# A change to a kernel

A Trainium2 kernel in raw Bass. Each change is traced through the code before it is run; then its result is given, and at the end why.

## The inputs

The reference program's inputs, by name, type and shape:

~~~text
r_gnn_feature: float32 [512, 128]
ids: int32 [512, 33]
tbl_0: float32 [12500, 128]
tbl_1: float32 [1000, 128]
tbl_2: float32 [1000, 128]
tbl_3: float32 [12500, 128]
tbl_4: float32 [1000, 128]
tbl_5: float32 [12500, 128]
tbl_6: float32 [1000, 128]
tbl_7: float32 [1000, 128]
tbl_8: float32 [1250, 128]
tbl_9: float32 [125000, 128]
tbl_10: float32 [1250, 128]
tbl_11: float32 [12500, 128]
tbl_12: float32 [1000, 128]
tbl_13: float32 [1000, 128]
tbl_14: float32 [1000, 128]
tbl_15: float32 [12500, 128]
tbl_16: float32 [12500, 128]
tbl_17: float32 [1000, 128]
tbl_18: float32 [1250, 128]
tbl_19: float32 [1000, 128]
tbl_20: float32 [1250, 128]
tbl_21: float32 [1250, 128]
tbl_22: float32 [1250, 128]
tbl_23: float32 [1250, 128]
tbl_24: float32 [1250, 128]
tbl_25: float32 [12500, 128]
tbl_26: float32 [12500, 128]
tbl_27: float32 [1250, 128]
tbl_28: float32 [1250, 128]
tbl_29: float32 [1250, 128]
tbl_30: float32 [1250, 128]
tbl_31: float32 [1250, 128]
tbl_32: float32 [1000, 128]
W_top1: float32 [384, 512]
b_top1: float32 [512]
W_top2: float32 [512, 256]
b_top2: float32 [256]
W_top3: float32 [256, 1]
L0_rec_attn_W: float32 [128, 128]
L0_rec_attn_b: float32 [128]
~~~

## The kernel

This version passes the check below. Parts that the changes do not touch are left out, as marked.

~~~python
from contextlib import ExitStack
import concourse.bass as bass
from concourse import mybir
F32 = mybir.dt.float32
I32 = mybir.dt.int32
ALU = mybir.AluOpType
ACT = mybir.ActivationFunctionType
AX = mybir.AxisListType
P = 128
FIELDS = 33
HOPS = FIELDS // 2
WIDE = FIELDS + HOPS
PAIRS = FIELDS * HOPS
CUT = HOPS * HOPS
HALVES = ((0, CUT), (CUT, PAIRS))
BATCH = 512
TILES = BATCH // P
QUADS = 4
STEPS = P // QUADS
SIDE = FIELDS - 1
BAND = SIDE * WIDE
GROUP = P // SIDE
GPB = 3
ROWS = GROUP * GPB
POOLS = P // ROWS
LEFT_GROUPS = P // GROUP - POOLS * GPB
LEFT = LEFT_GROUPS * GROUP
POOL_N = POOLS + 1
CHUNK = 4
CHUNKS = FIELDS // CHUNK + 1
BANKF = 512
SCALE = 100.0
POOL_AT = 8
TRANS_AT = 20
MLP1_AT, MLP2_AT = 29, 31
MLP3_AT = 1
LAST = TILES - 1
L_POOL_AT = 25
STAGE_M = (0, 18, 28, STEPS)
L_BATCHES = STAGE_M[1] * QUADS // ROWS
TAIL_ROW = ROWS * L_BATCHES
TAIL_GROUPS = (P - TAIL_ROW) // GROUP
TAIL_POOLS = -(-TAIL_GROUPS // GPB)
EARLY_GROUPS = (STAGE_M[2] * QUADS - TAIL_ROW) // GROUP
TAIL_BEFORE = 2
MLP_CUT = TAIL_ROW + TAIL_BEFORE * ROWS
MLP_PARTS = ((0, 0, P), (2, 0, P), (3, 0, MLP_CUT), (1, 0, P), (3, MLP_CUT, P))
T0, T2, T3A, T1, T3B = range(len(MLP_PARTS))
LAG = 2
EARLY_STEPS = 6
BLOCK_I = CHUNK
BLOCKS = HOPS // BLOCK_I
BLOCK = BLOCK_I * HOPS
UNIT_STEPS = 2
UNIT = UNIT_STEPS * QUADS * BLOCK
UNITS = EARLY_STEPS // UNIT_STEPS
EARLY_UNITS = BLOCKS * UNITS
H1, H2 = 512, 256
K1, C1, C2 = 3, H1 // P, H2 // P
def flat(tensor_ap, offset, dims):
    return bass.AP(tensor=tensor_ap.tensor, offset=offset, ap=dims)
def build(nc, gnn, ids, tables, w_top1, b_top1, w_top2, b_top2, w_top3, attn_w, attn_b, out):
    fields_dram = nc.dram_tensor("fields_scratch", (BATCH * SIDE, P), F32, kind="Internal").ap()
    band_dram = nc.dram_tensor("band_scratch", (P, BAND), F32, kind="Internal").ap()
    with ExitStack() as ctx:
        def sb(name, shape, dtype=F32):
            return ctx.enter_context(nc.sbuf_tensor(name, shape, dtype))
        def sem(name):
            return ctx.enter_context(nc.semaphore(name))
# ... lines 70 to 86 left out
        zeros = sb("zeros", [P, BAND])
        rows = sb("rows", [P, 2, GPB, P])
        band = sb("band", [P, 2, GPB, GROUP, WIDE])
        pooled = sb("pooled", [P, ROWS * FIELDS])
        tail_rows = sb("tail_rows", [P, TAIL_GROUPS, P])
        tail_band = sb("tail_band", [P, TAIL_GROUPS, GROUP, WIDE])
        attn_out = sb("attn_out", [P, TILES, P])
        w1 = sb("w1", [P, K1, H1])
        w2 = sb("w2", [P, C1, H2])
        w3 = sb("w3", [P, C2])
        b1 = sb("b1", [P, C1])
        b2 = sb("b2", [P, C2])
        ab = sb("ab", [P, 1])
        h1_gnn = sb("h1_gnn", [P, C1, BATCH])
        h1_sum = sb("h1_sum", [P, C1, 2 * P])
        h1 = sb("h1", [P, C1, 2 * P])
        h2 = sb("h2", [P, C2, 2 * P])
        y = sb("y", [1, BATCH])
        x_ps = ctx.enter_context(nc.psum_tensor("x_ps", [P, 4, BANKF], F32))
        s_ps = ctx.enter_context(nc.psum_tensor("s_ps", [P, 2, BANKF], F32))
        m_ps = ctx.enter_context(nc.psum_tensor("m_ps", [P, 2, BANKF], F32))
        ids_loaded = sem("ids_loaded")
        gnn_loaded = sem("gnn_loaded")
# ... lines 110 to 123 left out
        turn_copied = sem("turn_copied")
# ... lines 125 to 143 left out
        layer2_done = sem("layer2_done")
        layer3_done = sem("layer3_done")
        h1_ready = sem("h1_ready")
        h2_ready = sem("h2_ready")
        y_ready = sem("y_ready")
# ... lines 149 to 154 left out
        h1_summed = sem("h1_summed")
# ... lines 156 to 160 left out
        all_scores = flat(s_ps[:, :, :], score_at[0], [[2 * BANKF, P], [1, PAIRS]])
        gathered_per_tile = [16 * (FIELDS - CHUNK * (CHUNKS // 2)), 16 * CHUNK * (CHUNKS // 2)]
        stored_per_tile = 16 * (SIDE // CHUNK // 2)
        pool_per_batch = 16 * (1 + GROUP)
        pool_per_tile = [pool_per_batch * (POOLS // 2 + 1), pool_per_batch * (POOLS // 2)]
        bands_per_stage = 16 * 2 * QUADS
        def early_at(tensor, u):
            return tensor[:, 0 if 4 <= u < 8 else 1, u % 4, 0:UNIT]
        def x_bank(q, h, late):
            return q if late else 2 * (q % 2) + h
        def gathered_by(t, c):
            if c == CHUNKS - 1:
                return gathered_per_tile[0] * t
            return gathered_per_tile[c % 2] * (t - 1) + 16 * CHUNK * (c // 2 + 1)
        def pools_through(part):
            tile = MLP_PARTS[part][0]
            if tile < LAST:
                return POOL_N * (tile + 1)
            return POOL_N * LAST + L_BATCHES + (TAIL_BEFORE if part == T3A else TAIL_POOLS)
        def mlp_banks(part):
            if part == T0:
                return m_ps[:, 1, :], m_ps[:, 1, :], m_ps[:, 0, :]
            return x_ps[:, 3, :] if part in (T2, T3A) else m_ps[:, 1, :], s_ps[:, 0, :], s_ps[:, 1, :]
        def mlp_columns(part):
            t, b_start, b_end = MLP_PARTS[part]
            return slice(P, 2 * P) if part == T1 else slice(b_start, b_end)
        def issue_bands(queue, stage, m0, m1, main=range(QUADS), turned_around=range(QUADS), done=band_stored):
            queue.wait_ge(attn_ready, stage + 1)
            for q in main:
                queue.dma_start(flat(band_dram, (QUADS * m0 + q) * BAND + 1,
                                     [[QUADS * BAND, m1 - m0], [WIDE + 1, SIDE], [1, HOPS]]),
                                attn[32 * q + m0:32 * q + m1, 0:SIDE * HOPS].rearrange("b (i k) -> b i k", k=HOPS)
                                ).then_inc(done, 16)
            for q in turned_around:
                queue.dma_start(flat(band_dram, (QUADS * m0 + q) * BAND + SIDE,
                                     [[QUADS * BAND, m1 - m0], [WIDE, HOPS]]),
                                attn[32 * q + m0:32 * q + m1, SIDE * HOPS:PAIRS],
                                allow_slow_non_contiguous=True).then_inc(done, 16)
        def issue_tail_bands(queue, stage):
            if stage == 1:
                queue.wait_ge(band_stored, bands_per_stage * (LAST + 2))
            else:
                queue.wait_ge(band_stored, bands_per_stage * (LAST + 3) - 16 * 2)
                queue.wait_ge(last_turned_stored, 16 * 2)
            first, end = ((0, EARLY_GROUPS), (EARLY_GROUPS, TAIL_GROUPS))[stage - 1]
            for r in range(GROUP):
                queue.dma_start(tail_band[r * SIDE:(r + 1) * SIDE, first:end, r, :],
                                flat(band_dram, (TAIL_ROW + GROUP * first + r) * BAND,
                                     [[WIDE, SIDE], [GROUP * BAND, end - first], [1, WIDE]])
                                ).then_inc(tail_band_loaded[stage - 1], 16)
# ... lines 211 to 213 left out
        def _(sp):
# ... lines 215 to 222 left out
            def store_chunk(t, c, half, count):
                sp.wait_ge(gathered[half], count)
                sp.dma_start(
                    flat(fields_dram, t * P * SIDE * P + c * (CHUNK * P), [[SIDE * P, P], [1, CHUNK * P]]),
                    ring[:, half * CHUNK:half * CHUNK + CHUNK, :].rearrange("p f d -> p (f d)"),
                ).then_inc(stored[half], 16)
            def store_tile(t):
                with sp.Fori(0, CHUNKS // 2) as i:
                    for half in range(2):
                        store_chunk(t, 2 * i + half, half,
                                    gathered_per_tile[half] * (t - 1) + 16 * CHUNK + 16 * CHUNK * i)
            def store_bands(stage, m0, m1):
                issue_bands(sp, stage, m0, m1)
                sp.wait_ge(band_stored, bands_per_stage * (stage + 1))
            def fields_stored(t):
                if t == 0:
                    sp.wait_ge(first_stored, 16 * (SIDE // CHUNK))
                else:
                    for half in range(2):
                        sp.wait_ge(stored[half], stored_per_tile * t)
            def load_pool(t, slot, free_at, row, groups=GPB):
                if free_at is not None:
                    sp.wait_ge(pool_done, free_at)
                sp.dma_start(rows[:, slot, 0:groups, :],
                             flat(fields_dram, (t * P + row) * (SIDE * P),
                                  [[P, P], [GROUP * SIDE * P, groups], [1, P]])
                             ).then_inc(pool_loaded[slot], 16)
                for r in range(GROUP):
                    sp.dma_start(band[r * SIDE:(r + 1) * SIDE, slot, 0:groups, r, :],
                                 flat(band_dram, row * BAND + r * BAND,
                                      [[WIDE, SIDE], [GROUP * BAND, groups], [1, WIDE]])
                                 ).then_inc(pool_loaded[slot], 16)
            def pool_inputs(t):
                fields_stored(t)
                for k in range(2):
                    load_pool(t, k, POOL_N * t if t else None, ROWS * k)
                with sp.Fori(1, POOLS // 2) as i:
                    for slot in range(2):
                        load_pool(t, slot, 2 * i + (POOL_N * t + slot - 1), 2 * ROWS * i + ROWS * slot)
                load_pool(t, 0, POOL_N * t + POOLS - 1, POOLS * ROWS, LEFT_GROUPS)
                for slot in range(2):
                    sp.wait_ge(pool_loaded[slot], pool_per_tile[slot] * (t + 1))
# ... lines 265 to 283 left out
            issue_tail_bands(sp, 2)
            sp.wait_ge(y_ready, len(MLP_PARTS))
            sp.dma_start(out.rearrange("b o -> o b"), y[:, :]).then_inc(y_stored, 16)
            sp.wait_ge(y_stored, 16)
        @block.gpsimd
        def _(pool):
# ... lines 290 to 300 left out
            def gather_chunk(t, c):
                half = c % 2
                before = CHUNKS * t + (c - 1 if c == 0 else c - 2)
                if t > 1 or c >= 2:
                    pool.wait_ge(turned, before + 1)
                    pool.wait_ge(stored[half], stored_per_tile * (t - 1) + 16 * (c // 2))
                for j in range(min(CHUNK, FIELDS - CHUNK * c)):
                    field = CHUNK * c + j
                    pool.indirect_dma_start(
                        ring[:, half * CHUNK + j, :], None, tables[field],
                        bass.IndirectOffsetOnAxis(ap=idx[:, t, field:field + 1], axis=0),
                    ).then_inc(gathered[half], 16)
            def fold(view, done):
                pool.tensor_tensor(view[:, :, 0:HOPS], view[:, :, 0:HOPS], view[:, :, FIELDS:WIDE],
                                   ALU.add).then_inc(done, 1)
            def fold_batch(slot, loaded):
                pool.wait_ge(pool_loaded[slot], loaded)
                fold(band[:, slot, :, :, :].rearrange("p g r w -> p (g r) w"), folded)
            def fold_tile(t):
                with pool.Fori(0, POOLS // 2) as i:
                    for slot in range(2):
                        fold_batch(slot, pool_per_batch * i + (pool_per_tile[slot] * t + pool_per_batch))
                pool.wait_ge(pool_loaded[0], pool_per_tile[0] * (t + 1))
                fold(band[:, 0, 0:LEFT_GROUPS, :, :].rearrange("p g r w -> p (g r) w"), folded)
# ... lines 325 to 342 left out
        def _(pe):
            def pair_products(n, slot, first=False, late=False):
                for q in range(QUADS):
                    if q == 0:
                        pe.wait_ge(inner_ready, QUADS * n + QUADS)
                    for h in range(1 if late else 0, 2):
# ... lines 349 to 355 left out
                        pe.matmul(x_ps[:, x_bank(q, h, late), 0:hi - lo], attn_w_t[:, :],
                                  inner[:, slot, q, lo:hi], start=True, stop=True
                                  ).then_inc(x_ready, 2 if late else 1)
            def scores(n, slot, start=False, stop=False, reopened=False, late=False,
                       opened_early=False):
                pe.wait_ge(fm_ready, 2 * QUADS * n + 2 * QUADS)
                pe.wait_ge(col_ready, n + 1)
                for h in range(1 if late else 0, 2):
                    lo, hi = HALVES[h]
                    for q in range(QUADS):
                        mm = pe.matmul(s_ps[32 * q:32 * q + 32, h, score_at[h]:score_at[h] + hi - lo],
                                       gnn_col[:, slot, q, :], fm[:, slot, q, lo:hi],
                                       start=start, stop=stop, skip_group_check=reopened or (opened_early and h == 0))
                mm.then_inc(scores_done, 1)
            def turn_first(c):
                width = min(CHUNK, FIELDS - CHUNK * c)
                pe.wait_ge(first_gathered[c], 16 * width)
                if c >= 2:
                    pe.wait_ge(turn_copied, c - 1)
                for j in range(width):
                    mm = pe.transpose(m_ps[:, c % 2, j * P:(j + 1) * P], first_fields[:, CHUNK * c + j, :], ident[:, :])
                mm.then_inc(turned, 1)
            def open_early_scores():
                pe.wait_ge(cleared, 4)
                for q in range(QUADS):
                    pe.matmul(s_ps[32 * q:32 * q + 32, 0, score_at[0]:BANKF], zeros[:, 0:32], zeros[:, 0:CUT],
                              start=True, stop=True)
            def early_product(u):
                pe.wait_ge(early_inner, u + 1)
                if u < 4:
                    pe.wait_ge(gnn_layer_read, u + 1)
                else:
                    pe.wait_ge(early_fm, u - 3)
                pe.matmul(x_ps[:, u % 4, 0:UNIT], attn_w_t[:, :], early_at(inner, u),
                          start=True, stop=True).then_inc(early_x, 1)
            def early_scores(u):
                block, pair = u // UNITS, u % UNITS
                pe.wait_ge(early_fm, u + 1)
                at = score_at[0] + block * BLOCK
                for r in range(UNIT_STEPS):
                    for q in range(QUADS):
                        row = (r * QUADS + q) * BLOCK
                        mm = pe.matmul(s_ps[32 * q:32 * q + 32, 0, at:at + BLOCK],
                                       gnn_diag[:, UNIT_STEPS * pair + r, q, :], early_at(fm, u)[:, row:row + BLOCK],
                                       start=False, stop=True, skip_group_check=True)
                mm.then_inc(early_scored, 1)
            def turn_chunk(half, width, count, copied):
                pe.wait_ge(gathered[half], count)
                if copied is not None:
                    pe.wait_ge(turn_copied, copied)
                for j in range(width):
                    mm = pe.transpose(m_ps[:, half, j * P:(j + 1) * P], ring[:, half * CHUNK + j, :], ident[:, :])
                mm.then_inc(turned, 1)
            def pool_group(bank, g, fields, bands, done):
                mm = pe.matmul(bank[:, g * GROUP * FIELDS:(g + 1) * GROUP * FIELDS].rearrange("p (r w) -> p r w", w=FIELDS),
                               fields, bands[:, :, 0:FIELDS], start=True, stop=True)
                if done:
                    mm.then_inc(pool_done, 1)
            def pool_batch(ready, slot, read, groups=GPB):
                pe.wait_ge(folded, ready)
                if read is not None:
                    pe.wait_ge(pool_read, read)
                for g in range(groups):
                    pool_group(m_ps[:, slot, :], g, rows[:, slot, g, :], band[:, slot, g, :, :], g == groups - 1)
            def pool_first(t, k):
                if t == LAST:
                    pe.wait_ge(pool_read, POOL_N * LAST)
                elif t == 1:
                    if k == 0:
                        pe.wait_ge(y_ready, T0 + 1)
                    else:
                        pe.wait_ge(h2_ready, C2 * (T0 + 1))
                pool_batch(POOL_N * t + k + 1, k, None)
            def pool_left(t):
                pool_batch(POOL_N * (t + 1), 0, POOL_N * t + POOLS - 1, LEFT_GROUPS)
            def mlp_layer1(part):
                t, b_start, b_end = MLP_PARTS[part]
                pe.wait_ge(pool_summed, pools_through(part))
                if part == T0:
                    pe.wait_ge(turn_copied, CHUNKS * (T0 + 3) - 1)
                if part == T2:
                    pe.wait_ge(fm_ready, 2 * BATCH)
                if part == T1:
                    pe.wait_ge(pool_read, POOL_N * LAST + L_BATCHES)
                for c in range(C1):
                    mm = pe.matmul(mlp_banks(part)[0][:, c * P + b_start:c * P + b_end], w1[:, 1, c * P:(c + 1) * P],
                                   attn_out[:, t, b_start:b_end], start=True, stop=True)
                mm.then_inc(layer1_done, 1)
            def mlp_layer2(part):
                t, b_start, b_end = MLP_PARTS[part]
                pe.wait_ge(h1_ready, part + 1)
                if part == T2:
                    pe.wait_ge(exp_done, LAST + 3)
                for c in range(C2):
                    for k in range(C1):
                        mm = pe.matmul(mlp_banks(part)[1][:, c * P + b_start:c * P + b_end], w2[:, k, c * P:(c + 1) * P],
                                       h1[:, k, mlp_columns(part)], start=(k == 0), stop=(k == C1 - 1))
                mm.then_inc(layer2_done, 1)
            def mlp_layer3(part):
                t, b_start, b_end = MLP_PARTS[part]
                pe.wait_ge(h2_ready, C2 * (part + 1))
                if part > T2:
                    pe.wait_ge(y_ready, part)
                for k in range(C2):
                    mm = pe.matmul(mlp_banks(part)[2][0:1, b_start:b_end], w3[:, k:k + 1], h2[:, k, mlp_columns(part)],
                                   start=(k == 0), stop=(k == C2 - 1))
                mm.then_inc(layer3_done, 1)
            pe.wait_ge(ident_ready, 1)
            pe.wait_ge(gnn_loaded, 32)
            pe.transpose(m_ps[:, 0, 0:P], attn_w_nat[:, :], ident[:, :]).then_inc(setup_turned, 1)
            for t in range(TILES):
                mm = pe.transpose(m_ps[:, 1, t * P:(t + 1) * P], gnn_nat[:, t, :], ident[:, :])
            mm.then_inc(setup_turned, 1)
            pe.wait_ge(setup_copied, 2)
            for c in range(BLOCKS + 1):
# ... lines 471 to 474 left out
                for k in (0, 2):
                    mm = pe.matmul(x_ps[:, c - 1, :], w1[:, k, (c - 1) * P:c * P], gnn_t[:, :],
                                   start=(k == 0), stop=(k == 2))
                mm.then_inc(gnn_layer_done, 1)
                if c == BLOCKS - 1:
                    open_early_scores()
# ... lines 481 to 488 left out
            for t in range(TILES):
# ... lines 490 to 492 left out
                if t > 0:
                    scores(base - 1, 1, stop=True, opened_early=(t == 1))
                else:
                    early_scores(EARLY_UNITS - 1)
                pair_products(base + 1, 1, late=late)
                if t > 0:
                    pe.wait_ge(exp_done, t)
                scores(base, 0, start=True, late=late)
                if t == 2:
                    mlp_layer3(T0)
                for s in range(2, POOL_AT + 2):
                    late = t == 0 and s < EARLY_STEPS
                    late_before = t == 0 and s - 1 < EARLY_STEPS
                    pair_products(base + s, s % 2, late=late)
                    scores(base + s - 1, (s - 1) % 2, late=late_before, opened_early=t == 0 and not late_before)
                    if t > 0 and s >= POOL_AT:
                        pool_first(t - 1, s - POOL_AT)
                with pe.Fori(1, POOLS // 2) as i:
                    for j in range(2):
                        pair_products(2 * i + (base + POOL_AT + j), j)
                        scores(2 * i + (base + POOL_AT + j - 1), 1 - j, opened_early=(t == 0))
                        if t > 0:
                            pool_batch(2 * i + (POOL_N * (t - 1) + j + 1), j,
                                       2 * i + (POOL_N * (t - 1) + j - 1))
                if t == LAST:
                    break
# ... lines 519 to 523 left out
                for s in (TRANS_AT, TRANS_AT + 1):
# ... lines 525 to 527 left out
                    if t > 0:
                        pe.wait_ge(pool_read, POOL_N * t)
                    turn_chunk(c, CHUNK, gathered_by(t + 1, c), CHUNKS * (t + 1))
                with pe.Fori(1, CHUNKS // 2) as i:
                    for j in range(2):
                        pair_products(2 * i + (base + TRANS_AT + j), j)
                        scores(2 * i + (base + TRANS_AT + j - 1), 1 - j, opened_early=(t == 0))
                        turn_chunk(j, CHUNK, 16 * CHUNK * i + (gathered_per_tile[j] * t + 16 * CHUNK),
                                   2 * i + (CHUNKS * (t + 1) + j - 1))
                for s in range(28, STEPS):
                    pair_products(base + s, s % 2)
                    scores(base + s - 1, (s - 1) % 2, opened_early=(t == 0))
                    if s == 28:
                        turn_chunk(0, 1, gathered_by(t + 1, CHUNKS - 1), CHUNKS * (t + 1) + 7)
                    if t == 1 and s == MLP1_AT:
                        mlp_layer1(T0)
                    if t == 1 and s == MLP2_AT:
                        mlp_layer2(T0)
            base = STEPS * LAST
            def own_pool(k):
                if k < 2:
                    pool_first(LAST, k)
                else:
                    pool_batch(POOL_N * LAST + k + 1, k % 2, POOL_N * LAST + k - 1)
            for s in range(POOL_AT + POOLS, STEPS):
                pair_products(base + s, s % 2)
# ... lines 554 to 556 left out
                if s == POOL_AT + POOLS:
                    pool_left(LAST - 1)
                if L_POOL_AT <= s < L_POOL_AT + L_BATCHES:
                    own_pool(s - L_POOL_AT)
            scores(STEPS * TILES - 1, 1, stop=True, reopened=True)
            mlp_layer1(T2)
            pe.wait_ge(tail_rows_loaded, 16)
            for g in range(TAIL_GROUPS):
                k = g // GPB
                if g == 0:
                    pe.wait_ge(tail_band_folded, 1)
                if g == TAIL_BEFORE * GPB:
                    mlp_layer2(T2)
                if k == 3 and g % GPB == 0:
                    mlp_layer3(T2)
                    mlp_layer1(T3A)
                    mlp_layer1(T1)
                    mlp_layer2(T3A)
                if g == EARLY_GROUPS:
                    pe.wait_ge(tail_band_folded, 2)
                if k == TAIL_POOLS - 1:
                    pe.wait_ge(pool_read, POOL_N * LAST + L_BATCHES - 1)
                pool_group(tail_banks[k], g % GPB, tail_rows[:, g, :], tail_band[:, g, :, :],
                           g % GPB == GPB - 1 or g == TAIL_GROUPS - 1)
            mlp_layer3(T3A)
            mlp_layer2(T1)
            mlp_layer1(T3B)
            mlp_layer3(T1)
            mlp_layer2(T3B)
            mlp_layer3(T3B)
        @block.scalar
        def _(act):
            act.dma_start(ab[:, :], attn_b.rearrange("(p o) -> p o", o=1)).then_inc(biases_loaded, 16)
            act.dma_start(b1[:, :], b_top1.rearrange("(c p) -> p c", p=P),
                          allow_slow_non_contiguous=True).then_inc(biases_loaded, 16)
            act.dma_start(b2[:, :], b_top2.rearrange("(c p) -> p c", p=P),
                          allow_slow_non_contiguous=True).then_inc(biases_loaded, 16)
            act.wait_ge(ids_loaded, 16)
            act.dma_start(w1[:, :, :], w_top1.rearrange("(k p) n -> p k n", p=P)).then_inc(w1_loaded, 16)
            def relus(n, slot, first=False, stage=None, late=False):
                for q in range(QUADS):
                    if q == 0 and first:
                        act.wait_ge(early_scored, (8, EARLY_UNITS)[slot])
                    elif q == 0:
                        act.wait_ge(scores_done, n - 1)
                    for h in range(1 if late else 0, 2):
                        act.wait_ge(x_ready, 2 * QUADS * n + (2 * q + h + 1))
                        lo, hi = HALVES[h]
                        act.activation(fm[:, slot, q, lo:hi], x_ps[:, x_bank(q, h, late), 0:hi - lo],
                                       ACT.Relu, bias=ab[:, 0:1]).then_inc(fm_ready, 2 if late else 1)
                    if q == 0 and stage is not None:
                        exp_rows(stage)
            def exp_rows(stage):
                act.wait_ge(max_ready, stage + 1)
                if stage > 0:
                    act.wait_ge(attn_ready, stage)
                act.activation(exps[:, :], all_scores, ACT.Exp,
                               bias=neg_max[:, 0:1], accum_out=exp_sum[:, 0:1]).then_inc(exp_done, 1)
            def mlp_relu2(part):
                t, b_start, b_end = MLP_PARTS[part]
                act.wait_ge(layer2_done, part + 1)
                for c in range(C2):
                    act.activation(h2[:, c, mlp_columns(part)], mlp_banks(part)[1][:, c * P + b_start:c * P + b_end], ACT.Relu,
                                   bias=b2[:, c:c + 1]).then_inc(h2_ready, 1)
            def mlp_out(part):
                t, b_start, b_end = MLP_PARTS[part]
                act.wait_ge(layer3_done, part + 1)
                act.activation(y[0:1, t * P + b_start:t * P + b_end], mlp_banks(part)[2][0:1, b_start:b_end],
                               ACT.Copy).then_inc(y_ready, 1)
            act.wait_ge(biases_loaded, 48)
            for c in range(C1):
                act.wait_ge(gnn_layer_done, c + 1)
                act.activation(h1_gnn[:, c, :], x_ps[:, c, :], ACT.Identity,
                               bias=b1[:, c:c + 1]).then_inc(gnn_layer_read, 1)
            act.wait_ge(turned, C1 + 1)
            act.dma_start(w2[:, :, :], w_top2.rearrange("(k p) n -> p k n", p=P)).then_inc(w23_loaded, 16)
            act.dma_start(w3[:, :], w_top3.rearrange("(k p) o -> p (k o)", p=P),
                          allow_slow_non_contiguous=True).then_inc(w23_loaded, 16)
            for u in range(EARLY_UNITS):
                act.wait_ge(early_x, u + 1)
                if u >= 8:
                    act.wait_ge(early_scored, u - 7)
                act.activation(early_at(fm, u), x_ps[:, u % 4, 0:UNIT], ACT.Relu,
                               bias=ab[:, 0:1]).then_inc(early_fm, 1)
            for t in range(TILES):
                base = STEPS * t
                late = t == 0
                relus(base, 0, first=late, late=late)
                relus(base + 1, 1, first=late, late=late, stage=t - 1 if t > 0 else None)
                if t == 0:
                    for s in range(2, EARLY_STEPS):
                        relus(s, s % 2, late=True)
                if t == 2:
                    mlp_out(T0)
                with act.Fori(EARLY_STEPS // 2 if t == 0 else 1, 9 if t == LAST else 14) as i:
                    for j in range(2):
                        relus(2 * i + (base + j), j)
                for s in range(18 if t == LAST else 28, STEPS):
                    relus(base + s, s % 2,
                          stage=LAST + STAGE_M.index(s - 1) - 1 if t == LAST and s - 1 in STAGE_M else None)
                    if t == 1 and s == MLP2_AT:
                        mlp_relu2(T0)
            exp_rows(LAST + 2)
            for part in (T2, T3A, T1, T3B):
                mlp_relu2(part)
                mlp_out(part)
        @block.vector
        def _(dve):
            def product(n, slot, t, m, late=False):
                if late and m < 2:
                    dve.wait_ge(early_x, (8, EARLY_UNITS)[m])
                else:
                    dve.wait_ge(x_ready, 2 * QUADS * n - 2 * QUADS)
                e = e_t[t % 2][:, :, :]
                i0 = HOPS if late else 0
                at = m * (QUADS * WIDE) + i0
                dve.tensor_tensor(
                    inner[:, slot, :, i0 * HOPS:PAIRS].rearrange("p q (i k) -> p q i k", k=HOPS),
# ... lines 675 to 677 left out
            def early_unit(u):
                block, pair = u // UNITS, u % UNITS
                if u >= 8:
                    dve.wait_ge(early_x, u - 7)
                e = e_t[0][:, :, :]
                n_rows = UNIT_STEPS * QUADS
                at = pair * n_rows * WIDE + block * BLOCK_I
                dve.tensor_tensor(
                    early_at(inner, u).rearrange("p (r i k) -> p r i k", i=BLOCK_I, k=HOPS),
                    flat(e, at, [[P * WIDE, P], [WIDE, n_rows], [1, BLOCK_I], [0, HOPS]]),
                    flat(e, at + 1, [[P * WIDE, P], [WIDE, n_rows], [1, BLOCK_I], [1, HOPS]]),
                    ALU.mult).then_inc(early_inner, 1)
            def diagonals(t):
                dve.tensor_copy(flat(gnn_diag[:, :, :, :], 0,
                                     [[STEPS * QUADS * 32, P], [32, QUADS], [QUADS * 32 + 1, STEPS]]),
                                gnn_t[:, t * P:(t + 1) * P].rearrange("a (m q) -> a q m", q=QUADS)
                                ).then_inc(diag_ready, 1)
                dve.wait_ge(diag_ready, t + 1)
            def column(n, slot, m, first=False):
                if not first:
                    dve.wait_ge(scores_done, n - 1)
                dve.tensor_copy(gnn_col[:, slot, :, :],
                                flat(gnn_diag[:, :, :, :], m * (QUADS * 32), [[STEPS * QUADS * 32, P], [32, QUADS], [1, 32]])
                                ).then_inc(col_ready, 1)
            def copy_chunk(t, field, half, width, count, again):
                dve.wait_ge(turned, count)
                src = flat(m_ps[:, :, :], half * BANKF, [[2 * BANKF, P], [1, P], [P, width]])
                e = e_t[t % 2][:, :, :]
                cp = dve.tensor_copy(flat(e, field, [[P * WIDE, P], [WIDE, P], [1, width]]), src)
                if again:
                    cp = dve.tensor_copy(flat(e, field + FIELDS, [[P * WIDE, P], [WIDE, P], [1, width]]), src)
                cp.then_inc(turn_copied, 1)
            def pool_sum(t, count, bank, row, n_rows):
                dve.wait_ge(pool_done, count)
                sums = pooled[:, 0:n_rows * FIELDS].rearrange("p (r w) -> p r w", w=FIELDS)
                dve.tensor_tensor(sums, bank[:, 0:n_rows * FIELDS].rearrange("p (r w) -> p r w", w=FIELDS),
                                  flat(e_t[t % 2][:, :, :], row * WIDE, [[P * WIDE, P], [WIDE, n_rows], [1, FIELDS]]),
                                  ALU.mult).then_inc(pool_read, 1)
                dve.wait_ge(pool_read, count)
                dve.tensor_reduce(flat(attn_out[:, :, :], t * P + row, [[TILES * P, P], [1, n_rows]]),
                                  sums, AX.X, ALU.add).then_inc(pool_summed, 1)
                dve.wait_ge(pool_summed, count)
            def own_pool_sum(k):
                pool_sum(LAST, POOL_N * LAST + k + 1, m_ps[:, k % 2, :], ROWS * k, ROWS)
            def row_max(stage, steps):
                dve.wait_ge(scores_done, steps)
                if stage > 0:
                    dve.wait_ge(exp_done, stage)
                dve.tensor_reduce(neg_max[:, 0:1], all_scores, AX.X, ALU.max,
                                  negate=True).then_inc(max_ready, 1)
            def normalise(stage):
                dve.wait_ge(exp_done, stage + 1)
                dve.reciprocal(inv_sum[:, :], exp_sum[:, :]).then_inc(inv_ready, 1)
                dve.wait_ge(inv_ready, stage + 1)
                if stage > 0:
                    dve.wait_ge(band_stored, bands_per_stage * stage)
                dve.tensor_scalar(attn[:, :], exps[:, :], inv_sum[:, 0:1], SCALE, ALU.mult,
                                  ALU.mult).then_inc(attn_ready, 1)
            def mlp_relu1(part):
                t, b_start, b_end = MLP_PARTS[part]
                dve.wait_ge(layer1_done, part + 1)
                cols = mlp_columns(part)
                dve.tensor_tensor(h1_sum[:, :, cols], mlp_banks(part)[0].rearrange("p (c b) -> p c b", c=C1)[:, :, b_start:b_end],
                                  h1_gnn[:, :, t * P + b_start:t * P + b_end], ALU.add).then_inc(h1_summed, 1)
                dve.wait_ge(h1_summed, part + 1)
                dve.tensor_scalar(h1[:, :, cols], h1_sum[:, :, cols], 0.0, None, ALU.max).then_inc(h1_ready, 1)
            dve.wait_ge(setup_turned, 1)
            dve.tensor_copy(attn_w_t[:, :], m_ps[:, 0, 0:P]).then_inc(setup_copied, 1)
            dve.wait_ge(setup_turned, 2)
            dve.tensor_copy(gnn_t[:, :], m_ps[:, 1, :]).then_inc(setup_copied, 1)
            dve.memset(gnn_diag[:, :, :, :], 0.0).then_inc(cleared, 1)
            dve.memset(band[:, :, :, :, :], 0.0).then_inc(cleared, 1)
# ... lines 750 to 753 left out
            diagonals(0)
            for c in range(CHUNKS):
                copy_chunk(0, CHUNK * c, c % 2, min(CHUNK, FIELDS - CHUNK * c), c + 1, c < HOPS // CHUNK)
                if BLOCKS <= c < 2 * BLOCKS:
                    dve.wait_ge(turn_copied, c + 1)
                    for pair in range(UNITS):
                        early_unit((c - BLOCKS) * UNITS + pair)
            dve.wait_ge(gnn_layer_read, C1)
            for t in range(TILES):
                base = STEPS * t
                dve.wait_ge(turn_copied, CHUNKS * (t + 1))
                late = t == 0
                product(base, 0, t, 0, late=late)
# ... lines 767 to 796 left out
                if t == 0:
                    dve.wait_ge(first_stored, 16 * (SIDE // CHUNK))
                for first_chunk, last_chunk in ((0, HOPS // CHUNK), (HOPS // CHUNK, CHUNKS - 1)):
                    with dve.Fori(first_chunk // 2, last_chunk // 2) as i:
                        for j in range(2):
                            s0 = TRANS_AT + LAG + j
                            product(2 * i + (base + s0), j, t, 2 * i + s0)
                            column(2 * i + (base + s0), j, 2 * i + s0)
                            copy_chunk(t + 1, 2 * CHUNK * i + CHUNK * j, j, CHUNK,
                                       2 * i + (CHUNKS * (t + 1) + j + 1), first_chunk == 0)
                for s in (30, 31):
                    product(base + s, s % 2, t, s)
                    column(base + s, s % 2, s)
                    if s == 30:
                        copy_chunk(t + 1, FIELDS - 1, 0, 1, CHUNKS * (t + 2), False)
                    if t == 1 and s == MLP1_AT + LAG:
                        mlp_relu1(T0)
            base = STEPS * LAST
            for s in range(20, STEPS):
                if s - LAG in STAGE_M:
                    row_max(LAST + STAGE_M.index(s - LAG) - 1, base + s - LAG)
                product(base + s, s % 2, LAST, s)
                column(base + s, s % 2, s)
                if s - LAG in STAGE_M:
                    normalise(LAST + STAGE_M.index(s - LAG) - 1)
                if s == 20:
                    pool_sum(LAST - 1, POOL_N * LAST, m_ps[:, 0, :], POOLS * ROWS, LEFT)
                if s >= L_POOL_AT + LAG:
                    own_pool_sum(s - LAG - L_POOL_AT)
            own_pool_sum(L_BATCHES - 1)
            row_max(LAST + 2, STEPS * TILES)
            mlp_relu1(T2)
            normalise(LAST + 2)
            for k in range(TAIL_POOLS):
                row = TAIL_ROW + k * ROWS
                pool_sum(LAST, POOL_N * LAST + L_BATCHES + k + 1, tail_banks[k], row, min(ROWS, P - row))
                if k == TAIL_BEFORE - 1:
                    mlp_relu1(T3A)
                    mlp_relu1(T1)
            mlp_relu1(T3B)
_INS = (["r_gnn_feature", "ids"] + [f"tbl_{f}" for f in range(FIELDS)]
        + ["W_top1", "b_top1", "W_top2", "b_top2", "W_top3", "L0_rec_attn_W", "L0_rec_attn_b"])
def kernel(**inputs):
    import numpy as np
    import concourse.bacc as bacc
# ... lines 842 to 844 left out
    for name in _INS:
        a = np.ascontiguousarray(inputs[name])
        arrays[f"in_{name}"] = a
        ap[name] = nc.dram_tensor(f"in_{name}", a.shape, mybir.dt.from_np(a.dtype), kind="ExternalInput").ap()
    out = nc.dram_tensor("out_y", (BATCH, 1), F32, kind="ExternalOutput").ap()
# ... lines 850 to 854 left out
~~~

## The check

Each version is built for the chip and then run in the instruction-level simulator with its race detector on. The run must end, and the outputs must be finite and agree with the reference within bounds. A version can fail by a data race, a semaphore race, a deadlock, NaN or inf, wrong values, a read of memory that it has not written, or a refusal by the build. The simulator fills memory that was never written with NaN and refuses most reads of bytes that still belong to an earlier tile.

## Change 1, to the kernel above

~~~diff
--- before.py
+++ after.py
@@ -32,8 +32,6 @@
 SCALE = 100.0
 POOL_AT = 8
 TRANS_AT = 20
-MLP1_AT, MLP2_AT = 29, 31
-MLP3_AT = 1
 LAST = TILES - 1
 L_POOL_AT = 25
 STAGE_M = (0, 18, 28, STEPS)
@@ -43,9 +41,9 @@
 TAIL_POOLS = -(-TAIL_GROUPS // GPB)
 EARLY_GROUPS = (STAGE_M[2] * QUADS - TAIL_ROW) // GROUP
 TAIL_BEFORE = 2
-MLP_CUT = TAIL_ROW + TAIL_BEFORE * ROWS
-MLP_PARTS = ((0, 0, P), (2, 0, P), (3, 0, MLP_CUT), (1, 0, P), (3, MLP_CUT, P))
-T0, T2, T3A, T1, T3B = range(len(MLP_PARTS))
+MLP_CUT = LAST * P + TAIL_ROW + TAIL_BEFORE * ROWS
+MLP_PARTS = ((LAST * P - P, LAST * P, 0), (LAST * P, MLP_CUT, 0), (0, 2 * P, P), (MLP_CUT, BATCH, MLP_CUT - LAST * P))
+T2, T3A, T01, T3B = range(len(MLP_PARTS))
 LAG = 2
 EARLY_STEPS = 6
 BLOCK_I = CHUNK
@@ -90,7 +88,7 @@
         pooled = sb("pooled", [P, ROWS * FIELDS])
         tail_rows = sb("tail_rows", [P, TAIL_GROUPS, P])
         tail_band = sb("tail_band", [P, TAIL_GROUPS, GROUP, WIDE])
-        attn_out = sb("attn_out", [P, TILES, P])
+        attn_out = sb("attn_out", [P, BATCH])
         w1 = sb("w1", [P, K1, H1])
         w2 = sb("w2", [P, C1, H2])
         w3 = sb("w3", [P, C2])
@@ -98,9 +96,9 @@
         b2 = sb("b2", [P, C2])
         ab = sb("ab", [P, 1])
         h1_gnn = sb("h1_gnn", [P, C1, BATCH])
-        h1_sum = sb("h1_sum", [P, C1, 2 * P])
-        h1 = sb("h1", [P, C1, 2 * P])
-        h2 = sb("h2", [P, C2, 2 * P])
+        h1_sum = sb("h1_sum", [P, C1, 3 * P])
+        h1 = sb("h1", [P, C1, 3 * P])
+        h2 = sb("h2", [P, C2, 3 * P])
         y = sb("y", [1, BATCH])
         x_ps = ctx.enter_context(nc.psum_tensor("x_ps", [P, 4, BANKF], F32))
         s_ps = ctx.enter_context(nc.psum_tensor("s_ps", [P, 2, BANKF], F32))
@@ -173,17 +171,27 @@
                 return gathered_per_tile[0] * t
             return gathered_per_tile[c % 2] * (t - 1) + 16 * CHUNK * (c // 2 + 1)
         def pools_through(part):
-            tile = MLP_PARTS[part][0]
-            if tile < LAST:
-                return POOL_N * (tile + 1)
-            return POOL_N * LAST + L_BATCHES + (TAIL_BEFORE if part == T3A else TAIL_POOLS)
-        def mlp_banks(part):
-            if part == T0:
-                return m_ps[:, 1, :], m_ps[:, 1, :], m_ps[:, 0, :]
-            return x_ps[:, 3, :] if part in (T2, T3A) else m_ps[:, 1, :], s_ps[:, 0, :], s_ps[:, 1, :]
-        def mlp_columns(part):
-            t, b_start, b_end = MLP_PARTS[part]
-            return slice(P, 2 * P) if part == T1 else slice(b_start, b_end)
+            if part == T3A:
+                return POOL_N * LAST + L_BATCHES + TAIL_BEFORE
+            if part == T3B:
+                return POOL_N * LAST + L_BATCHES + TAIL_POOLS
+            return POOL_N * (MLP_PARTS[part][1] // P)
+        def chunk(bank, c, pitch, n):
+            return bank[:, c * pitch:c * pitch + n]
+        def layer1_psum(part, c):
+            n = MLP_PARTS[part][1] - MLP_PARTS[part][0]
+            if part == T01:
+                return chunk(m_ps[:, c // 2, :], c % 2, 2 * P, n)
+            return chunk(x_ps[:, 3, :] if part in (T2, T3A) else m_ps[:, 1, :], c, P, n)
+        def layer2_psum(part, c):
+            n = MLP_PARTS[part][1] - MLP_PARTS[part][0]
+            return chunk(x_ps[:, 0, :], c, 2 * P, n) if part == T01 else chunk(s_ps[:, 0, :], c, P, n)
+        def layer3_psum(part):
+            n = MLP_PARTS[part][1] - MLP_PARTS[part][0]
+            return (x_ps[:, 1, :] if part == T01 else s_ps[:, 1, :])[0:1, 0:n]
+        def hidden(h, part):
+            start, end, at = MLP_PARTS[part]
+            return h[:, :, at:at + end - start]
         def issue_bands(queue, stage, m0, m1, main=range(QUADS), turned_around=range(QUADS), done=band_stored):
             queue.wait_ge(attn_ready, stage + 1)
             for q in main:
@@ -420,44 +428,34 @@
             def pool_first(t, k):
                 if t == LAST:
                     pe.wait_ge(pool_read, POOL_N * LAST)
-                elif t == 1:
-                    if k == 0:
-                        pe.wait_ge(y_ready, T0 + 1)
-                    else:
-                        pe.wait_ge(h2_ready, C2 * (T0 + 1))
                 pool_batch(POOL_N * t + k + 1, k, None)
             def pool_left(t):
                 pool_batch(POOL_N * (t + 1), 0, POOL_N * t + POOLS - 1, LEFT_GROUPS)
             def mlp_layer1(part):
-                t, b_start, b_end = MLP_PARTS[part]
                 pe.wait_ge(pool_summed, pools_through(part))
-                if part == T0:
-                    pe.wait_ge(turn_copied, CHUNKS * (T0 + 3) - 1)
                 if part == T2:
                     pe.wait_ge(fm_ready, 2 * BATCH)
-                if part == T1:
+                if part == T01:
                     pe.wait_ge(pool_read, POOL_N * LAST + L_BATCHES)
                 for c in range(C1):
-                    mm = pe.matmul(mlp_banks(part)[0][:, c * P + b_start:c * P + b_end], w1[:, 1, c * P:(c + 1) * P],
-                                   attn_out[:, t, b_start:b_end], start=True, stop=True)
+                    mm = pe.matmul(layer1_psum(part, c), w1[:, 1, c * P:(c + 1) * P],
+                                   attn_out[:, MLP_PARTS[part][0]:MLP_PARTS[part][1]], start=True, stop=True)
                 mm.then_inc(layer1_done, 1)
-            def mlp_layer2(part):
-                t, b_start, b_end = MLP_PARTS[part]
+            def mlp_layer2(part, chunks=range(C2)):
                 pe.wait_ge(h1_ready, part + 1)
                 if part == T2:
                     pe.wait_ge(exp_done, LAST + 3)
-                for c in range(C2):
+                for c in chunks:
                     for k in range(C1):
-                        mm = pe.matmul(mlp_banks(part)[1][:, c * P + b_start:c * P + b_end], w2[:, k, c * P:(c + 1) * P],
-                                       h1[:, k, mlp_columns(part)], start=(k == 0), stop=(k == C1 - 1))
-                mm.then_inc(layer2_done, 1)
+                        mm = pe.matmul(layer2_psum(part, c), w2[:, k, c * P:(c + 1) * P],
+                                       hidden(h1, part)[:, k, :], start=(k == 0), stop=(k == C1 - 1))
+                    mm.then_inc(layer2_done, 1)
             def mlp_layer3(part):
-                t, b_start, b_end = MLP_PARTS[part]
                 pe.wait_ge(h2_ready, C2 * (part + 1))
                 if part > T2:
                     pe.wait_ge(y_ready, part)
                 for k in range(C2):
-                    mm = pe.matmul(mlp_banks(part)[2][0:1, b_start:b_end], w3[:, k:k + 1], h2[:, k, mlp_columns(part)],
+                    mm = pe.matmul(layer3_psum(part), w3[:, k:k + 1], hidden(h2, part)[:, k, :],
                                    start=(k == 0), stop=(k == C2 - 1))
                 mm.then_inc(layer3_done, 1)
             pe.wait_ge(ident_ready, 1)
@@ -498,8 +496,6 @@
                 if t > 0:
                     pe.wait_ge(exp_done, t)
                 scores(base, 0, start=True, late=late)
-                if t == 2:
-                    mlp_layer3(T0)
                 for s in range(2, POOL_AT + 2):
                     late = t == 0 and s < EARLY_STEPS
                     late_before = t == 0 and s - 1 < EARLY_STEPS
@@ -539,10 +535,6 @@
                     scores(base + s - 1, (s - 1) % 2, opened_early=(t == 0))
                     if s == 28:
                         turn_chunk(0, 1, gathered_by(t + 1, CHUNKS - 1), CHUNKS * (t + 1) + 7)
-                    if t == 1 and s == MLP1_AT:
-                        mlp_layer1(T0)
-                    if t == 1 and s == MLP2_AT:
-                        mlp_layer2(T0)
             base = STEPS * LAST
             def own_pool(k):
                 if k < 2:
@@ -570,18 +562,19 @@
                 if k == 3 and g % GPB == 0:
                     mlp_layer3(T2)
                     mlp_layer1(T3A)
-                    mlp_layer1(T1)
+                    mlp_layer1(T01)
                     mlp_layer2(T3A)
                 if g == EARLY_GROUPS:
+                    mlp_layer2(T01, (0,))
                     pe.wait_ge(tail_band_folded, 2)
                 if k == TAIL_POOLS - 1:
                     pe.wait_ge(pool_read, POOL_N * LAST + L_BATCHES - 1)
                 pool_group(tail_banks[k], g % GPB, tail_rows[:, g, :], tail_band[:, g, :, :],
                            g % GPB == GPB - 1 or g == TAIL_GROUPS - 1)
             mlp_layer3(T3A)
-            mlp_layer2(T1)
+            mlp_layer2(T01, (1,))
             mlp_layer1(T3B)
-            mlp_layer3(T1)
+            mlp_layer3(T01)
             mlp_layer2(T3B)
             mlp_layer3(T3B)
         @block.scalar
@@ -613,15 +606,13 @@
                 act.activation(exps[:, :], all_scores, ACT.Exp,
                                bias=neg_max[:, 0:1], accum_out=exp_sum[:, 0:1]).then_inc(exp_done, 1)
             def mlp_relu2(part):
-                t, b_start, b_end = MLP_PARTS[part]
-                act.wait_ge(layer2_done, part + 1)
+                act.wait_ge(layer2_done, C2 * part + C2)
                 for c in range(C2):
-                    act.activation(h2[:, c, mlp_columns(part)], mlp_banks(part)[1][:, c * P + b_start:c * P + b_end], ACT.Relu,
+                    act.activation(hidden(h2, part)[:, c, :], layer2_psum(part, c), ACT.Relu,
                                    bias=b2[:, c:c + 1]).then_inc(h2_ready, 1)
             def mlp_out(part):
-                t, b_start, b_end = MLP_PARTS[part]
                 act.wait_ge(layer3_done, part + 1)
-                act.activation(y[0:1, t * P + b_start:t * P + b_end], mlp_banks(part)[2][0:1, b_start:b_end],
+                act.activation(y[0:1, MLP_PARTS[part][0]:MLP_PARTS[part][1]], layer3_psum(part),
                                ACT.Copy).then_inc(y_ready, 1)
             act.wait_ge(biases_loaded, 48)
             for c in range(C1):
@@ -646,18 +637,14 @@
                 if t == 0:
                     for s in range(2, EARLY_STEPS):
                         relus(s, s % 2, late=True)
-                if t == 2:
-                    mlp_out(T0)
                 with act.Fori(EARLY_STEPS // 2 if t == 0 else 1, 9 if t == LAST else 14) as i:
                     for j in range(2):
                         relus(2 * i + (base + j), j)
                 for s in range(18 if t == LAST else 28, STEPS):
                     relus(base + s, s % 2,
                           stage=LAST + STAGE_M.index(s - 1) - 1 if t == LAST and s - 1 in STAGE_M else None)
-                    if t == 1 and s == MLP2_AT:
-                        mlp_relu2(T0)
             exp_rows(LAST + 2)
-            for part in (T2, T3A, T1, T3B):
+            for part in range(len(MLP_PARTS)):
                 mlp_relu2(part)
                 mlp_out(part)
         @block.vector
@@ -714,7 +701,7 @@
                                   flat(e_t[t % 2][:, :, :], row * WIDE, [[P * WIDE, P], [WIDE, n_rows], [1, FIELDS]]),
                                   ALU.mult).then_inc(pool_read, 1)
                 dve.wait_ge(pool_read, count)
-                dve.tensor_reduce(flat(attn_out[:, :, :], t * P + row, [[TILES * P, P], [1, n_rows]]),
+                dve.tensor_reduce(flat(attn_out[:, :], t * P + row, [[BATCH, P], [1, n_rows]]),
                                   sums, AX.X, ALU.add).then_inc(pool_summed, 1)
                 dve.wait_ge(pool_summed, count)
             def own_pool_sum(k):
@@ -734,13 +721,16 @@
                 dve.tensor_scalar(attn[:, :], exps[:, :], inv_sum[:, 0:1], SCALE, ALU.mult,
                                   ALU.mult).then_inc(attn_ready, 1)
             def mlp_relu1(part):
-                t, b_start, b_end = MLP_PARTS[part]
+                start, end, _ = MLP_PARTS[part]
+                if part == T01:
+                    psum = m_ps[:, :, :].rearrange("p j n -> p (j n)").rearrange("p (c b) -> p c b", c=C1)
+                else:
+                    psum = (m_ps if part == T3B else x_ps)[:, 1 if part == T3B else 3, :].rearrange("p (c b) -> p c b", c=C1)
                 dve.wait_ge(layer1_done, part + 1)
-                cols = mlp_columns(part)
-                dve.tensor_tensor(h1_sum[:, :, cols], mlp_banks(part)[0].rearrange("p (c b) -> p c b", c=C1)[:, :, b_start:b_end],
-                                  h1_gnn[:, :, t * P + b_start:t * P + b_end], ALU.add).then_inc(h1_summed, 1)
+                dve.tensor_tensor(hidden(h1_sum, part), psum[:, :, 0:end - start],
+                                  h1_gnn[:, :, start:end], ALU.add).then_inc(h1_summed, 1)
                 dve.wait_ge(h1_summed, part + 1)
-                dve.tensor_scalar(h1[:, :, cols], h1_sum[:, :, cols], 0.0, None, ALU.max).then_inc(h1_ready, 1)
+                dve.tensor_scalar(hidden(h1, part), hidden(h1_sum, part), 0.0, None, ALU.max).then_inc(h1_ready, 1)
             dve.wait_ge(setup_turned, 1)
             dve.tensor_copy(attn_w_t[:, :], m_ps[:, 0, 0:P]).then_inc(setup_copied, 1)
             dve.wait_ge(setup_turned, 2)
@@ -809,8 +799,6 @@
                     column(base + s, s % 2, s)
                     if s == 30:
                         copy_chunk(t + 1, FIELDS - 1, 0, 1, CHUNKS * (t + 2), False)
-                    if t == 1 and s == MLP1_AT + LAG:
-                        mlp_relu1(T0)
             base = STEPS * LAST
             for s in range(20, STEPS):
                 if s - LAG in STAGE_M:
@@ -832,7 +820,7 @@
                 pool_sum(LAST, POOL_N * LAST + L_BATCHES + k + 1, tail_banks[k], row, min(ROWS, P - row))
                 if k == TAIL_BEFORE - 1:
                     mlp_relu1(T3A)
-                    mlp_relu1(T1)
+                    mlp_relu1(T01)
             mlp_relu1(T3B)
 _INS = (["r_gnn_feature", "ids"] + [f"tbl_{f}" for f in range(FIELDS)]
         + ["W_top1", "b_top1", "W_top2", "b_top2", "W_top3", "L0_rec_attn_W", "L0_rec_attn_b"])
~~~

### Trace

1. The diff, in order.
   - Constants: MLP1_AT, MLP2_AT and MLP3_AT go; MLP_CUT becomes an absolute column; MLP_PARTS becomes four (start, end, column) triples, T2, T3A, T01, T3B.
   - `attn_out` becomes [P, BATCH]; `h1_sum`, `h1`, `h2` widen to 3*P columns.
   - Helpers: `pools_through`, `layer1_psum`, `layer2_psum`, `layer3_psum`, `hidden` replace `mlp_banks` and `mlp_columns`.
   - PE: two waits leave `pool_first`; layers 1 to 3 use the helpers; `layer2_done` rises once per chunk; T0's calls in tiles 1 and 2 go; T01's layer 2 is split, chunk 0 at g == EARLY_GROUPS, chunk 1 after the tail.
   - ACT: the `layer2_done` count is C2*part+C2; T0's calls go; the loop covers all parts.
   - DVE: `mlp_relu1` reads both m_ps banks for T01; T0's call goes; the `attn_out` pitch is written as BATCH.

2. Constants. SIDE=32, GROUP=4, ROWS=12, POOLS=10, POOL_N=11, L_BATCHES=18*4//12=6, TAIL_ROW=72, TAIL_GROUPS=14, TAIL_POOLS=5, EARLY_GROUPS=(112-72)/4=10. MLP_CUT=384+72+24=480. Parts: T2 (256,384,0), T3A (384,480,0), T01 (0,256,128), T3B (480,512,96). Hidden columns are 0:128, 0:96, 128:384, 96:128; the largest end is 384 = 3*P. The output columns cover 0 to 512 once.

3. Do the counting semaphores match? PE issues layer 1 as T2, T3A, T01, T3B, so `layer1_done` goes 1, 2, 3, 4, and DVE calls `mlp_relu1` in that order. Layer 2 runs T2 (to 2), T3A (4), T01 chunk 0 (5), chunk 1 (6), T3B (8). ACT waits 2, 4, 6, 8. `h2_ready` rises to 2, 4, 6, 8 against `C2 * (part + 1)`. Layer 3 runs in part order; `y_ready` waits are 1, 2, 3, and SP waits `len(MLP_PARTS)` = 4. All agree.

4. `pools_through`: T2 gives 11*3=33, T01 gives 11*2=22, T3A 33+6+2=41, T3B 44. These are the DVE `pool_summed` totals for tiles 0-2, 0-1, tails 0-1 and the end. `attn_out` bytes are written by `pool_sum` at t*128+row with pitch BATCH, the same flat layout as before, and all 256 columns of T01 exist by count 22.

5. Shapes. T01 layer 1 chunk c lies in m_ps bank c//2 at (c%2)*256, 256 columns. DVE flattens (j n) and splits c=4, giving b=256: chunk c starts at 256c, which is the same place. T3A writes 96 columns at pitch 128 of x_ps bank 3 and DVE reads `[:, :, 0:96]`; T3B writes 32 in m_ps bank 1. T01 layer 2 has chunks at 0 and 256 of x_ps bank 0, and layer 3 is one row of 256. Each matmul stays inside one bank. DVE has one PSUM input, as the Trainium skill's PSUM page requires.

6. Does chunk 1's start destroy chunk 0 in x_ps bank 0? That page says a first matmul clears written bits over the bank, not data. Chunk 0's group of four is complete by then, so nothing further adds to it. ACT reads only at `layer2_done` 6, after both chunks, so PE is not writing the bank while ACT reads.

7. m_ps. T01's layer 1 waits `pool_read >= 39`, so own batches 0 to 5, which alternate banks 0 and 1, are read. Next writers: the last tail pool waits for 38, which is own batch 4 in bank 0, so it points to m_ps bank 0. It starts at g=12. At g=10 `mlp_layer2(T01, (0,))` waits `h1_ready >= 3`, raised after DVE has read both m_ps banks of T01. That orders the bank 0 overwrite. T3B's layer 1 in bank 1 is behind the same wait.

8. x_ps banks 0 and 1 against the tail pools: does T01 overwrite an unread tail sum? `tail_banks` is defined in left-out lines. T3A's layer 1 at g=9 waits 41, so tails 0 and 1 are read. Tail 2 may still be unread, and tail 3 is open: group 9 is issued before chunk 0 and groups 10 and 11 after it. Chunk 0 needs bank 0 to be neither tail 2's nor tail 3's. If tail 3 reuses x_ps bank 0 its group 9 is clobbered. The printed lines do not settle it; this stays as a risk. Layer 3 in bank 1 follows `mlp_layer1(T3B)`, which waits for all 44 sums, so it is safe under any table. The same holds for chunk 1 against tails 0 to 2, but not for its order before that wait.

9. Reuse of s_ps. T3A's layer 2 in bank 0 follows `mlp_layer3(T2)`, which waits `h2_ready` 2, so ACT has read T2's sums. T3B's follows `mlp_layer3(T3A)` with 4. Bank 1 is guarded by the `y_ready` waits. T2's layer 2 keeps `exp_done` LAST+3.

10. SBUF reuse of hidden columns. DVE rewrites h1 0:96 for T3A after `layer1_done` 2, and PE issued T2's layer 2 earlier; the skill's TensorE page says matmuls complete in program order. h1 96:128 for T3B waits `layer1_done` 4. ACT rewrites h2 for T3A only after `mlp_out(T2)` waited `layer3_done` 1. T01's 128:384 overlaps nobody.

11. Removed waits. `pool_first(1, k)` waited on `y_ready` and `h2_ready` only because T0 held m_ps. With T0 gone the earlier users of those banks are tile 2's transposes; DVE waits `turn_copied >= 33` before tile 2's products, and PE waits `inner_ready` for those products before pooling. The removed `turn_copied` wait served T0 alone.

12. Deadlock. PE at g=9 needs `h2_ready` 2, sums 41, then `h1_ready` 2; at g=10 it needs `h1_ready` 3. DVE after tail 1 runs both relus, needing only `layer1_done` 2 and 3, issued before. Tail 2 was issued earlier by PE. ACT's T01 relu waits 6, which PE reaches after the tail without needing ACT beyond T3A. No cycle appears.

13. Space: h1_sum and h1 grow 2 KiB each and h2 1 KiB, 5 KiB per partition. The total cannot be formed, since allocations are left out.

14. Weighing. Counts, shapes, hidden columns and m_ps all close. The riskiest new access is T01's layer 2 in x_ps bank 0 at g=10. For tail 0 it closes by the `pool_summed` wait of 41; for tail 3 it depends on the unseen bank table. The placement of chunk 0 ahead of the last tail pool fits the banks, so a pass is expected, with wrong values or a race as the alternative.

Verdict before the run: it passes the check (chance of passing: 66 in 100).

### Result

The version passed the check.

## Why change 1 passed

A near version failed with a data race:

~~~text
PsumBankConflict: PSUM bank conflict (core 0): Activation READ(s_ps) and the earlier PE WRITE(s_ps) both use PSUM bank 4, partitions 0-31, and nothing orders them: the earlier instruction is PE instruction #2389 and engine Activation is only synchronized with PE instructions through #2385.
Prior Instruction I-4401 :  PE Matmult out=[dt.float32@s_ps_set+128:[[1024, 128], [1, 128]]] in=[dt.float32@h1_set+1152:[[1536, 128], [1, 128]], dt.float32@w2_set+896:[[1024, 128], [1, 128]]] start_tensor_calc=False stop_tensor_calc=True tile_size=(128, 128) tile_position=(0, 0)  update:S[layer2_done]++1
[cut]
~~~

From that version to this one:

~~~diff
--- before.py
+++ after.py
@@ -607,6 +607,6 @@
                                bias=neg_max[:, 0:1], accum_out=exp_sum[:, 0:1]).then_inc(exp_done, 1)
             def mlp_relu2(part):
+                act.wait_ge(layer2_done, C2 * part + C2)
                 for c in range(C2):
-                    act.wait_ge(layer2_done, C2 * part + c + 1)
                     act.activation(hidden(h2, part)[:, c, :], layer2_psum(part, c), ACT.Relu,
                                    bias=b2[:, c:c + 1]).then_inc(h2_ready, 1)
~~~

The easiest place to break was the new split of `layer2_done`. `mlp_layer2` now runs `mm.then_inc(layer2_done, 1)` once per chunk, and both chunks of a part share one PSUM bank: `s_ps[:, 0, :]` for T2, T3A and T3B, `x_ps[:, 0, :]` for T01.

`act.wait_ge(layer2_done, C2 * part + C2)`, placed ahead of the loop in `mlp_relu2`, makes ACT wait for 2, 4, 6 and 8. PE has then finished both chunks before ACT reads either.

The near version waited `C2 * part + c + 1` per chunk. For T2 that lets ACT read chunk 0 at count 1. The message names an Activation read of `s_ps` in bank 4, with ACT synchronized through PE #2385 and the write at #2389. That write goes to `s_ps_set+128` from `h1_set+1152` and `w2_set+896`: k = 3, c = 1, 128 columns, so T2's second chunk. Chunk 1's four matmuls fill the gap of four.

The columns are disjoint. The rule is in the message and the Trainium skill's PSUM page: two engines on one bank and quadrant collide whatever the columns.

On a chip. No chip run of this version is shown, and a pass in the simulator leaves that open.

The trace in hindsight. The forecast was right. Steps 3 and 6 decided it: ACT's waits of 2, 4, 6, 8, and "ACT reads only at `layer2_done` 6, after both chunks". Step 6 argued this for T01 only; the near version's message concerns T2.

Step 11 is false in "DVE waits `turn_copied >= 33`": CHUNKS is 9, so `CHUNKS * (t + 1)` at tile 2 is 27.

Step 8 is false in "The same holds for chunk 1 against tails 0 to 2": chunk 1 is issued before the wait for 44, and the waits ahead of it reach only 41, tails 0 and 1.

Steps 7 and 8 guessed at `tail_banks`, which is left out. The pass settles in the simulator that T01's use of x_ps bank 0 meets no unread tail.

To carry over. When a semaphore is changed to rise once per chunk and the chunks share a PSUM bank, check that the reader on another engine still waits for the last chunk's count, since disjoint columns do not keep a read and a matmul write apart.
